# Per-pair table lookup counts: two looked-up features gathered for the first tile pair, with a split first id load and reordered start-up

A Trainium2 kernel in raw Bass, reviewed for correctness before it was run.

## The reference

~~~python
import numpy as np
import jax
import jax.numpy as jnp
def _softmax(x, axis=-1):
    return jax.nn.softmax(x, axis=axis)
def _gelu(x):
    return jax.nn.gelu(x, approximate=True)
def _silu(x):
    return jax.nn.silu(x)
def _sigmoid(x):
    return jax.nn.sigmoid(x)
def _layernorm(x, axis=-1, eps=1e-05):
    m = jnp.mean(x, axis=axis, keepdims=True)
    v = jnp.var(x, axis=axis, keepdims=True)
    return (x - m) / jnp.sqrt(v + eps)
def _scatter_add(tgt, idx, src, axis=0):
    return tgt.at[idx].add(src)
def _segment_sum(src, seg, n):
    return jax.ops.segment_sum(src, seg, n)
kernel_name = 'mk_dlrm_tower_d1_rec_r8_282c28'
def setup_inputs(seed: int=0):
    np.random.seed(seed)
    _w = jnp.asarray
    def _rec_inputs():
        import jax
        import jax.numpy as jnp
        _tk = jax.random.key(seed)
        ids = jnp.stack([jax.random.randint(jax.random.fold_in(_tk, 200 + f), (2048,), 0, v, jnp.int32) for f, v in enumerate([1250, 1250, 125000, 1000, 1000, 1000, 12500, 1250, 1000, 1250, 1000, 1000, 1250, 12500, 1250, 12500, 1000, 1250, 1000, 1250, 12500, 1000, 1000, 12500, 1250, 12500])], axis=1)
        tbl_0 = 0.05 * jax.random.normal(jax.random.fold_in(_tk, 500 + 0), (1250, 128), jnp.float32)
        tbl_1 = 0.05 * jax.random.normal(jax.random.fold_in(_tk, 500 + 1), (1250, 128), jnp.float32)
        tbl_2 = 0.05 * jax.random.normal(jax.random.fold_in(_tk, 500 + 2), (125000, 128), jnp.float32)
        tbl_3 = 0.05 * jax.random.normal(jax.random.fold_in(_tk, 500 + 3), (1000, 128), jnp.float32)
        tbl_4 = 0.05 * jax.random.normal(jax.random.fold_in(_tk, 500 + 4), (1000, 128), jnp.float32)
        tbl_5 = 0.05 * jax.random.normal(jax.random.fold_in(_tk, 500 + 5), (1000, 128), jnp.float32)
        tbl_6 = 0.05 * jax.random.normal(jax.random.fold_in(_tk, 500 + 6), (12500, 128), jnp.float32)
        tbl_7 = 0.05 * jax.random.normal(jax.random.fold_in(_tk, 500 + 7), (1250, 128), jnp.float32)
        tbl_8 = 0.05 * jax.random.normal(jax.random.fold_in(_tk, 500 + 8), (1000, 128), jnp.float32)
        tbl_9 = 0.05 * jax.random.normal(jax.random.fold_in(_tk, 500 + 9), (1250, 128), jnp.float32)
        tbl_10 = 0.05 * jax.random.normal(jax.random.fold_in(_tk, 500 + 10), (1000, 128), jnp.float32)
        tbl_11 = 0.05 * jax.random.normal(jax.random.fold_in(_tk, 500 + 11), (1000, 128), jnp.float32)
        tbl_12 = 0.05 * jax.random.normal(jax.random.fold_in(_tk, 500 + 12), (1250, 128), jnp.float32)
        tbl_13 = 0.05 * jax.random.normal(jax.random.fold_in(_tk, 500 + 13), (12500, 128), jnp.float32)
        tbl_14 = 0.05 * jax.random.normal(jax.random.fold_in(_tk, 500 + 14), (1250, 128), jnp.float32)
        tbl_15 = 0.05 * jax.random.normal(jax.random.fold_in(_tk, 500 + 15), (12500, 128), jnp.float32)
        tbl_16 = 0.05 * jax.random.normal(jax.random.fold_in(_tk, 500 + 16), (1000, 128), jnp.float32)
        tbl_17 = 0.05 * jax.random.normal(jax.random.fold_in(_tk, 500 + 17), (1250, 128), jnp.float32)
        tbl_18 = 0.05 * jax.random.normal(jax.random.fold_in(_tk, 500 + 18), (1000, 128), jnp.float32)
        tbl_19 = 0.05 * jax.random.normal(jax.random.fold_in(_tk, 500 + 19), (1250, 128), jnp.float32)
        tbl_20 = 0.05 * jax.random.normal(jax.random.fold_in(_tk, 500 + 20), (12500, 128), jnp.float32)
        tbl_21 = 0.05 * jax.random.normal(jax.random.fold_in(_tk, 500 + 21), (1000, 128), jnp.float32)
        tbl_22 = 0.05 * jax.random.normal(jax.random.fold_in(_tk, 500 + 22), (1000, 128), jnp.float32)
        tbl_23 = 0.05 * jax.random.normal(jax.random.fold_in(_tk, 500 + 23), (12500, 128), jnp.float32)
        tbl_24 = 0.05 * jax.random.normal(jax.random.fold_in(_tk, 500 + 24), (1250, 128), jnp.float32)
        tbl_25 = 0.05 * jax.random.normal(jax.random.fold_in(_tk, 500 + 25), (12500, 128), jnp.float32)
        _rk = jax.random.fold_in(_tk, 7)
        r_dense_features = -0.000292821 + 1.00034 * jax.random.normal(jax.random.fold_in(_rk, 101), (2048, 128), jnp.float32)
        W_top1 = 0.0405887 * jax.random.normal(jax.random.fold_in(_tk, 801), (607, 512), jnp.float32)
        W_top2 = 0.0441942 * jax.random.normal(jax.random.fold_in(_tk, 802), (512, 256), jnp.float32)
        W_top3 = 0.0625 * jax.random.normal(jax.random.fold_in(_tk, 803), (256, 1), jnp.float32)
        b_top1 = jnp.zeros((512,), jnp.float32)
        b_top2 = jnp.zeros((256,), jnp.float32)
        return (r_dense_features, ids, tbl_0, tbl_1, tbl_2, tbl_3, tbl_4, tbl_5, tbl_6, tbl_7, tbl_8, tbl_9, tbl_10, tbl_11, tbl_12, tbl_13, tbl_14, tbl_15, tbl_16, tbl_17, tbl_18, tbl_19, tbl_20, tbl_21, tbl_22, tbl_23, tbl_24, tbl_25, W_top1, b_top1, W_top2, b_top2, W_top3)
    r_dense_features, ids, tbl_0, tbl_1, tbl_2, tbl_3, tbl_4, tbl_5, tbl_6, tbl_7, tbl_8, tbl_9, tbl_10, tbl_11, tbl_12, tbl_13, tbl_14, tbl_15, tbl_16, tbl_17, tbl_18, tbl_19, tbl_20, tbl_21, tbl_22, tbl_23, tbl_24, tbl_25, W_top1, b_top1, W_top2, b_top2, W_top3 = _rec_inputs()
    def _L0_rec_setup():
        import jax, jax.numpy as jnp
        import numpy as np
        F = 26
        _TRIU_I, _TRIU_J = np.triu_indices(F + 1, k=1)
        key = jax.random.key(seed)
        k1, k2 = jax.random.split(key)
        B, D = (4096, 128)
        dense_features = jax.random.normal(k1, (B, D), dtype=jnp.float32)
        sparse_features = jax.random.normal(k2, (B, F, D), dtype=jnp.float32)
        return {'dense_features': dense_features, 'sparse_features': sparse_features}
    _L0_rec_all = _L0_rec_setup()
    _L0_rec_in = {k: v for k, v in _L0_rec_all.items() if k in ()}
    del _L0_rec_all
    return {'r_dense_features': r_dense_features, 'ids': ids, 'tbl_0': tbl_0, 'tbl_1': tbl_1, 'tbl_2': tbl_2, 'tbl_3': tbl_3, 'tbl_4': tbl_4, 'tbl_5': tbl_5, 'tbl_6': tbl_6, 'tbl_7': tbl_7, 'tbl_8': tbl_8, 'tbl_9': tbl_9, 'tbl_10': tbl_10, 'tbl_11': tbl_11, 'tbl_12': tbl_12, 'tbl_13': tbl_13, 'tbl_14': tbl_14, 'tbl_15': tbl_15, 'tbl_16': tbl_16, 'tbl_17': tbl_17, 'tbl_18': tbl_18, 'tbl_19': tbl_19, 'tbl_20': tbl_20, 'tbl_21': tbl_21, 'tbl_22': tbl_22, 'tbl_23': tbl_23, 'tbl_24': tbl_24, 'tbl_25': tbl_25, 'W_top1': W_top1, 'b_top1': b_top1, 'W_top2': W_top2, 'b_top2': b_top2, 'W_top3': W_top3}
def reference(r_dense_features, ids, tbl_0, tbl_1, tbl_2, tbl_3, tbl_4, tbl_5, tbl_6, tbl_7, tbl_8, tbl_9, tbl_10, tbl_11, tbl_12, tbl_13, tbl_14, tbl_15, tbl_16, tbl_17, tbl_18, tbl_19, tbl_20, tbl_21, tbl_22, tbl_23, tbl_24, tbl_25, W_top1, b_top1, W_top2, b_top2, W_top3):
    import jax
    import jax.numpy as jnp
    def _L0_rec_ref(dense_features, sparse_features):
        import jax, jax.numpy as jnp
        import numpy as np
        F = 26
        _TRIU_I, _TRIU_J = np.triu_indices(F + 1, k=1)
        combined = jnp.concatenate([dense_features[:, None, :], sparse_features], axis=1)
        interactions = jnp.einsum('bfd,bgd->bfg', combined, combined)
        interactions_flat = interactions[:, _TRIU_I, _TRIU_J]
        return jnp.concatenate([dense_features, interactions_flat], axis=1)
    e = jnp.stack([tbl_0[ids[:, 0]], tbl_1[ids[:, 1]], tbl_2[ids[:, 2]], tbl_3[ids[:, 3]], tbl_4[ids[:, 4]], tbl_5[ids[:, 5]], tbl_6[ids[:, 6]], tbl_7[ids[:, 7]], tbl_8[ids[:, 8]], tbl_9[ids[:, 9]], tbl_10[ids[:, 10]], tbl_11[ids[:, 11]], tbl_12[ids[:, 12]], tbl_13[ids[:, 13]], tbl_14[ids[:, 14]], tbl_15[ids[:, 15]], tbl_16[ids[:, 16]], tbl_17[ids[:, 17]], tbl_18[ids[:, 18]], tbl_19[ids[:, 19]], tbl_20[ids[:, 20]], tbl_21[ids[:, 21]], tbl_22[ids[:, 22]], tbl_23[ids[:, 23]], tbl_24[ids[:, 24]], tbl_25[ids[:, 25]]], axis=1)
    z = _L0_rec_ref(r_dense_features, e)
    z = z.reshape(z.shape[0], -1)
    h = jnp.concatenate([z, r_dense_features], axis=1)
    h = jnp.maximum(h @ W_top1 + b_top1, 0.0)
    h = jnp.maximum(h @ W_top2 + b_top2, 0.0)
    y = h @ W_top3
    return y
_drawn_inputs = setup_inputs
def setup_inputs(seed=0):
    import zlib
    import numpy as np
    out = dict(_drawn_inputs(seed))
    spreads = {'b_top1': (0.0, 0.1), 'b_top2': (0.0, 0.1)}
    factors = {}
    for name, (base, spread) in spreads.items():
        noise = np.random.default_rng([zlib.crc32(name.encode()), seed]).standard_normal(out[name].shape)
        drawn = base * np.exp(spread * noise) if base else spread * noise
        out[name] = jnp.asarray(drawn.astype(out[name].dtype))
    for name, factor in factors.items():
        out[name] = (out[name] * factor).astype(out[name].dtype)
    return out
~~~

## The kernel before

This version passed the check below.

~~~python
from contextlib import ExitStack
import numpy as np
import concourse.bass as bass
from concourse import mybir
F32 = mybir.dt.float32
F32R = mybir.dt.float32r
I16 = mybir.dt.int16
I32 = mybir.dt.int32
ALU = mybir.AluOpType
ACT = mybir.ActivationFunctionType
B, D, NF = 2048, 128, 27
NE = NF - 1
P = 128
TILES = B // P
SLOTS = 32
NJ = NF - 1
Q, G = 4, P // 4
N1, N2 = 512, 256
VOCAB = [1250, 1250, 125000, 1000, 1000, 1000, 12500, 1250, 1000, 1250, 1000, 1000, 1250, 12500, 1250,
         12500, 1000, 1250, 1000, 1250, 12500, 1000, 1000, 12500, 1250, 12500]
VS = 1000
VC = 8
VPAD = VC * P
NHOT = 10
PER_GROUP = 4
LOOKED = [f for f, v in enumerate(VOCAB) if v == VS][:NHOT]
FETCHED = [f for f in range(NE) if f not in LOOKED]
NFETCH = len(FETCHED)
SLOT_FEATURE = [0] + [f + 1 for f in FETCHED] + [f + 1 for f in LOOKED]
def groups_of(t):
    slots = list(range(1, 1 + NFETCH))
    return [slots[a:a + PER_GROUP] for a in range(0, NFETCH, PER_GROUP)]
GROUPS = [(t, slots) for t in range(TILES) for slots in groups_of(t)]
FIRST = [[t for t, _ in GROUPS].index(t) for t in range(TILES)] + [len(GROUPS)]
PLACES = 6
ROWS_AT = [16 * sum(len(s) for _, s in GROUPS[i % PLACES:i + 1:PLACES]) for i in range(len(GROUPS))]
STEP = NHOT // 2
RING = 2
XT = 4
XD = 4
WIDE = 2 * P
HALVES = 2
ROW = P * NF + SLOTS - NF
BG = G // HALVES
RECTS = []
_at = 0
for _s in range(0, NJ, 3):
    _c = min(3, NJ - _s)
    RECTS.append((_s, _c, min(_s + 3, NJ), _at))
    _at += _c * RECTS[-1][2]
PAIRS = _at
KP = -(-PAIRS // P)
K1, K2 = KP + 1, N1 // P
M1, M2 = N1 // P, N2 // P
LOADS = 5
BATCHES = [(t, t + 1) for t in range(0, TILES - 2, 2)] + [(TILES - 2,), (TILES - 1,)]
PARTS = [(0, 1), (2, 3)]
def pair_rows():
    rows = np.full(KP * P, -1, np.int64)
    for s, c, r, off in RECTS:
        for a in range(c):
            for i in range(r):
                j = s + a + 1
                if i < j:
                    x, y = sorted((SLOT_FEATURE[i], SLOT_FEATURE[j]))
                    rows[off + a * r + i] = D + x * NF - x * (x + 1) // 2 + y - x - 1
    return rows
def build(nc, dense_t, ids, ids_hot, tables, hot_tables, w1p, w1a, w1b, b1, w2, b2, w3, out):
    with ExitStack() as ctx:
        def sb(name, shape, dt=F32):
            return ctx.enter_context(nc.sbuf_tensor(name, shape, dt))
        def sem(name):
            return ctx.enter_context(nc.semaphore(name))
        ident = sb("ident", [P, P])
        ids_sb = sb("ids_sb", [P, TILES, NE], I32)
        ids_16 = sb("ids_16", [P, 2, NHOT, WIDE], I16)
        row_of = sb("row_of", [P, VC])
        emb = sb("emb", [P, PLACES, PER_GROUP, D])
        table_sb = sb("table_sb", [P, NHOT, 2, VC, D], F32R)
        onehot = sb("onehot", [P, RING, VC, WIDE], F32R)
        xt = sb("xt", [P, XT, ROW])
        late = sb("late", [P, NJ * SLOTS + KP * WIDE + M2 * WIDE])
        stage = late[:, 0:2 * VC * D].rearrange("p (k c d) -> p k c d", k=2, c=VC)
        turned = late[:, 0:NJ * SLOTS].rearrange("p (j g) -> p j g", j=NJ)
        pairs_t = late[:, NJ * SLOTS:NJ * SLOTS + KP * WIDE].rearrange("p (c s) -> p c s", c=KP)
        h2 = late[:, NJ * SLOTS + KP * WIDE:].rearrange("p (m s) -> p m s", m=M2)
        dense_sb = sb("dense_sb", [P, XD, WIDE])
        pairs = sb("pairs", [P, 2, KP * P])
        h1 = sb("h1", [P, M1, WIDE])
        y_sb = sb("y_sb", [1, WIDE])
        w1_sb = sb("w1_sb", [P, K1, N1])
        w1b_sb = h1[:, 0:N1 // WIDE, :].rearrange("p m s -> p (m s)")
        w2_sb = sb("w2_sb", [P, K2, N2])
        w3_sb = sb("w3_sb", [P, M2])
        b1_sb = sb("b1_sb", [P, M1])
        b2_sb = sb("b2_sb", [P, M2])
        p_fetch = ctx.enter_context(nc.psum_tensor("p_fetch", [P, 2, PER_GROUP, P], F32))
        p_hot = ctx.enter_context(nc.psum_tensor("p_hot", [P, 2, 512], F32))
        pgram = ctx.enter_context(nc.psum_tensor("pgram", [P, HALVES, 512], F32))
        pmix = ctx.enter_context(nc.psum_tensor("pmix", [P, 512], F32))
        ph1 = ctx.enter_context(nc.psum_tensor("ph1", [P, 512], F32))
        ppairs = pmix[:, 0:KP * P].rearrange("p (k s) -> p k s", k=KP)
        s_zero = sem("s_zero")
        s_ident = sem("s_ident")
        s_row_of = sem("s_row_of")
        s_pads = sem("s_pads")
        s_ids = [sem("s_ids_first"), sem("s_ids_rest")]
        s_ids_hot = [sem(f"s_ids_hot{k}") for k in range(2)]
        s_dense = [sem(f"s_dense{k}") for k in range(XD)]
        s_weights = sem("s_weights")
        s_w1ab = sem("s_w1ab")
        s_w1 = sem("s_w1")
        s_stage = [sem(f"s_stage{k}") for k in range(2)]
        s_high = sem("s_high")
        s_low = sem("s_low")
        s_hot = sem("s_hot")
        s_looked = sem("s_looked")
        s_rows = [sem(f"s_rows{k}") for k in range(PLACES)]
        s_turned = sem("s_turned")
        s_x_fetch = sem("s_x_fetch")
        s_x_hot = sem("s_x_hot")
        s_x_dense = sem("s_x_dense")
        s_gram = sem("s_gram")
        s_flip = sem("s_flip")
        s_pick = [sem("s_pick_dve"), sem("s_pick_act")]
        s_pp = sem("s_pp")
        s_pe = sem("s_pe")
        s_l1 = sem("s_l1")
        s_r1 = sem("s_r1")
        s_l2 = sem("s_l2")
        s_r2 = sem("s_r2")
        s_l3 = sem("s_l3")
        s_y = sem("s_y")
        s_out = sem("s_out")
        block = ctx.enter_context(nc.Block())
        def wait(eng, s, value):
            if value > 0:
                eng.wait_ge(s, value)
        def features(t, first, n):
            rows = xt[:, t % XT, 0:P * NF].rearrange("p (g q f) -> p q g f", q=Q, f=NF)
            return rows[:, :, :, first:first + n]
        def dense_of(t, n):
            return dense_sb[:, t // 2 % XD, t % 2 * P:t % 2 * P + n]
        def pairs_bank(t):
            return ppairs if t < TILES - 1 else p_fetch[:, len(GROUPS) % 2, 0:KP, :]
        last_ph1 = [p_hot[:, 1, 0:P], p_fetch[:, (len(GROUPS) - 1) % 2, 0, :], p_hot[:, 0, 0:P], ph1[:, 0:P]]
        last_ph2 = [pgram[:, m, 0:P] for m in range(M2)]
        def layer1_bank(b, part):
            return p_hot[:, 0, :] if part == 1 and b == len(BATCHES) - 2 else ph1
        def width(b):
            return P * len(BATCHES[b])
        @block.sync
        def _(sp):
            def load_ids_hot(k):
                if k >= 2:
                    sp.wait_ge(s_hot, NHOT * (k - 1))
                sp.dma_start(ids_16[:, k % 2, :, :].rearrange("p n s -> p (n s)"),
                             ids_hot[k:k + 1, :].partition_broadcast(P)).then_inc(s_ids_hot[k % 2], 16)
            def load_table(n):
                if n >= 2:
                    sp.wait_ge(s_low, n - 1)
                sp.dma_start(stage[:, n % 2, :, :],
                             hot_tables[n].rearrange("(p c) d -> p c d", c=VC)).then_inc(s_stage[n % 2], 16)
            def load_dense(k):
                if k >= XD:
                    sp.wait_ge(s_l1, 2 * (k - XD) + 2)
                    sp.wait_ge(s_x_dense, 2 * (k - XD) + 2)
                sp.dma_start(dense_sb[:, k % XD, :], dense_t[:, bass.ts(k, WIDE)]).then_inc(s_dense[k % XD], 16)
            def store(b):
                sp.wait_ge(s_y, b + 1)
                first = P * BATCHES[b][0]
                sp.dma_start(out[first:first + width(b), :].rearrange("s o -> o s"),
                             y_sb[:, 0:width(b)]).then_inc(s_out, 16)
            sp.dma_start(ids_sb[:, 0, :], ids[:, 0, :]).then_inc(s_ids[0], 16)
            load_ids_hot(0)
            load_table(0)
            load_table(1)
            sp.dma_start(ids_sb[:, 1:TILES, :], ids[:, 1:TILES, :]).then_inc(s_ids[1], 16)
            load_dense(0)
            sp.dma_start(w1_sb[:, KP, :], w1a).then_inc(s_w1ab, 16)
            sp.dma_start(w1b_sb, w1b).then_inc(s_w1ab, 16)
            for n in range(2, NHOT - 2):
                load_table(n)
            load_ids_hot(1)
            for n in range(NHOT - 2, NHOT):
                load_table(n)
            load_dense(1)
            load_dense(2)
            load_dense(3)
            loads = [(w1_sb[:, 0:KP, :], w1p.rearrange("(c p) n -> p c n", p=P)),
                     (w2_sb[:], w2.rearrange("(c p) n -> p c n", p=P)),
                     (w3_sb[:], w3), (b1_sb[:], b1), (b2_sb[:], b2)]
            assert len(loads) == LOADS
            for dst, src in loads:
                sp.dma_start(dst, src).then_inc(s_weights, 16)
            for k in range(2, TILES // 2):
                load_ids_hot(k)
                if k >= 4:
                    store(k - 4)
                    load_dense(k)
            for b in range(TILES // 2 - 4, len(BATCHES)):
                store(b)
            sp.wait_ge(s_out, 16 * len(BATCHES))
        @block.gpsimd
        def _(pool):
            pool.memset(ident[:], 0.0).then_inc(s_zero, 1)
            pool.iota(row_of[:], pattern=[[1, VC]], base=0, channel_multiplier=VC,
                      allow_small_or_imprecise_dtypes=True).then_inc(s_row_of, 1)
            pool.wait_ge(s_zero, 1)
            pool.affine_select(out=ident[:], in_=ident[:], compare_op=ALU.not_equal, fill=1.0, base=0,
                               pattern=[[-1, P]], channel_multiplier=1).then_inc(s_ident, 1)
            def gather(i):
                t, slots = GROUPS[i]
                if i >= PLACES:
                    pool.wait_ge(s_turned, i - PLACES + 1)
                for n, slot in enumerate(slots):
                    f = SLOT_FEATURE[slot] - 1
                    pool.indirect_dma_start(
                        out=emb[:, i % PLACES, n, :], out_offset=None, in_=tables[f],
                        in_offset=bass.IndirectOffsetOnAxis(ap=ids_sb[:, t, f:f + 1], axis=0),
                    ).then_inc(s_rows[i % PLACES], 16)
            pool.wait_ge(s_ids[0], 16)
            for i in range(FIRST[1]):
                gather(i)
            pool.wait_ge(s_ids[1], 16)
            for i in range(FIRST[1], len(GROUPS)):
                gather(i)
        @block.tensor
        def _(pe):
            def turn(t, g):
                i = FIRST[t] + g
                pe.wait_ge(s_rows[i % PLACES], ROWS_AT[i])
                wait(pe, s_x_fetch, i - 1)
                for n in range(len(GROUPS[i][1])):
                    last = pe.transpose(p_fetch[:, i % 2, n, :], emb[:, i % PLACES, n, :], ident[:])
                last.then_inc(s_turned, 1)
            def look(k, table):
                at = NHOT * k + table
                wait(pe, s_x_hot, at - 1)
                pe.wait_ge(s_hot, at + 1)
                for part in range(2):
                    if k == 0:
                        pe.wait_ge((s_high, s_low)[part], table + 1)
                    for v in range(VC):
                        last = pe.matmul(p_hot[:, at % 2, 0:WIDE], table_sb[:, table, part, v, :], onehot[:, at % RING, v, :],
                                         start=(part == 0 and v == 0), stop=(part == 1 and v == VC - 1))
                last.then_inc(s_looked, 1)
            def gram(t, half):
                if half == 0:
                    pe.wait_ge(s_x_fetch, FIRST[t + 1])
                    pe.wait_ge(s_x_hot, NHOT * (t // 2 + 1))
                    pe.wait_ge(s_x_dense, t + 1)
                wait(pe, s_flip, HALVES * (t - 1) + half + 1)
                for c in range(BG):
                    for q in range(Q):
                        first = ((half * BG + c) * Q + q) * NF
                        last = pe.matmul(pgram[SLOTS * q:SLOTS * q + SLOTS, half, c * NJ:c * NJ + NJ],
                                         xt[:, t % XT, first:first + SLOTS], xt[:, t % XT, first + 1:first + NF],
                                         start=True, stop=True)
                last.then_inc(s_gram, 1)
            def turn_pairs(t, b):
                for s in s_pick:
                    pe.wait_ge(s, t + 1)
                wait(pe, s_pe, t)
                if t < TILES - 1:
                    wait(pe, s_y, b)
                else:
                    pe.wait_ge(s_x_fetch, len(GROUPS))
                for c in range(KP):
                    last = pe.transpose(pairs_bank(t)[:, c, :], pairs[:, t % 2, bass.ts(c, P)], ident[:])
                last.then_inc(s_pp, 1)
            def layer1(b, part):
                n = width(b)
                pe.wait_ge(s_pe, BATCHES[b][-1] + 1)
                pe.wait_ge(s_x_dense, BATCHES[b][0] + 1)
                pe.wait_ge(s_dense[(BATCHES[b][0] // 2) % XD], 16 * ((BATCHES[b][0] // 2) // XD + 1))
                if b < len(BATCHES) - 2 or part == 0:
                    wait(pe, s_r1, 2 * b + part)
                else:
                    pe.wait_ge(s_x_hot, NHOT * (TILES // 2))
                if (b, part) == (0, 0):
                    pe.wait_ge(s_weights, 16 * LOADS)
                    pe.wait_ge(s_w1, 1)
                for at, m in enumerate(PARTS[part]):
                    for c in range(K1):
                        rhs = pairs_t[:, c, 0:n] if c < KP else dense_of(BATCHES[b][0], n)
                        last = pe.matmul(layer1_bank(b, part)[:, at * n:at * n + n], w1_sb[:, c, bass.ts(m, P)], rhs,
                                         start=(c == 0), stop=(c == K1 - 1))
                last.then_inc(s_l1, 1)
            def layer2(b):
                n = width(b)
                wait(pe, s_y, b)
                for m in range(M2):
                    for c in range(K2):
                        if m == 0 and c % 2 == 0:
                            pe.wait_ge(s_r1, 2 * b + c // 2 + 1)
                        last = pe.matmul(pmix[:, m * n:m * n + n], w2_sb[:, c, bass.ts(m, P)], h1[:, c, 0:n],
                                         start=(c == 0), stop=(c == K2 - 1))
                last.then_inc(s_l2, 1)
            def layer3(b):
                n = width(b)
                pe.wait_ge(s_r2, b + 1)
                for c in range(M2):
                    last = pe.matmul(pmix[0:1, 0:n], w3_sb[:, c:c + 1], h2[:, c, 0:n], start=(c == 0),
                                     stop=(c == M2 - 1))
                last.then_inc(s_l3, 1)
            def last_layer1_dense():
                pe.wait_ge(s_x_fetch, len(GROUPS))
                pe.wait_ge(s_x_hot, NHOT * (TILES // 2))
                pe.wait_ge(s_r1, 2 * len(BATCHES) - 2)
                for m in range(M1):
                    pe.matmul(last_ph1[m], w1_sb[:, KP, bass.ts(m, P)], dense_of(TILES - 1, P), start=True, stop=False)
            def last_layers():
                b = len(BATCHES) - 1
                pe.wait_ge(s_pe, TILES)
                for m in range(M1):
                    for c in range(KP):
                        last = pe.matmul(last_ph1[m], w1_sb[:, c, bass.ts(m, P)], pairs_t[:, c, 0:P], start=False,
                                         stop=(c == KP - 1))
                    last.then_inc(s_l1, 1)
                layer3(b - 1)
                for s in s_pick:
                    pe.wait_ge(s, TILES)
                for m in range(M2):
                    for c in range(K2):
                        if m == 0:
                            pe.wait_ge(s_r1, 2 * b + c + 1)
                        last = pe.matmul(last_ph2[m], w2_sb[:, c, bass.ts(m, P)], h1[:, c, 0:P], start=(c == 0),
                                         stop=(c == K2 - 1))
                    last.then_inc(s_l2, 1)
                pe.wait_ge(s_y, b)
                for c in range(M2):
                    pe.wait_ge(s_r2, b + c + 1)
                    last = pe.matmul(pmix[0:1, 0:P], w3_sb[:, c:c + 1], h2[:, c, 0:P], start=(c == 0), stop=(c == M2 - 1))
                last.then_inc(s_l3, 1)
            pe.wait_ge(s_ident, 1)
            for table in range(NHOT):
                look(0, table)
                if table % 2 == 1 and table // 2 < FIRST[1]:
                    turn(0, table // 2)
            pe.wait_ge(s_pads, 3)
            for t in range(1, TILES - 1):
                k = (t + 1) // 2
                if t % 2 == 1:
                    look(k, 0)
                    turn(t, 0)
                    gram(t - 1, 0)
                    look(k, 1)
                    turn(t, 1)
                    gram(t - 1, 1)
                    look(k, 2)
                    if t >= 3:
                        layer1((t - 3) // 2, 0)
                    turn(t, 2)
                    look(k, 3)
                    if t >= 3:
                        layer1((t - 3) // 2, 1)
                    turn(t, 3)
                    look(k, 4)
                else:
                    look(k, 5)
                    turn(t, 0)
                    gram(t - 1, 0)
                    look(k, 6)
                    turn(t, 1)
                    if t >= 4:
                        layer2(t // 2 - 2)
                    gram(t - 1, 1)
                    look(k, 7)
                    turn(t, 2)
                    if t >= 4:
                        layer3(t // 2 - 2)
                    look(k, 8)
                    turn_pairs(t - 2, t // 2 - 1)
                    turn(t, 3)
                    look(k, 9)
                    turn_pairs(t - 1, t // 2 - 1)
            t = TILES - 1
            pair, one, two = len(BATCHES) - 3, len(BATCHES) - 2, len(BATCHES) - 1
            turn(t, 0)
            gram(t - 1, 0)
            gram(t - 1, 1)
            layer1(pair, 0)
            turn(t, 1)
            layer1(pair, 1)
            turn(t, 2)
            layer2(pair)
            turn(t, 3)
            layer3(pair)
            turn_pairs(t - 1, one)
            gram(t, 0)
            gram(t, 1)
            layer1(one, 0)
            layer1(one, 1)
            turn_pairs(t, two)
            layer2(one)
            last_layer1_dense()
            last_layers()
        def pick(eng, copy, t, rects, engine):
            eng.wait_ge(s_flip, HALVES * (t + 1))
            wait(eng, s_pp, t - 1)
            for s, c, r, off in rects:
                last = copy(pairs[:, t % 2, off:off + c * r].rearrange("p (c r) -> p c r", c=c),
                            turned[:, s:s + c, 0:r])
            last.then_inc(s_pick[engine], 1)
        @block.vector
        def _(dve):
            def copy(dst, src):
                return dve.tensor_copy(dst, src)
            def low_part(n):
                dve.wait_ge(s_high, n + 1)
                dve.tensor_tensor(table_sb[:, n, 1, :, :], stage[:, n % 2, :, :],
                                  table_sb[:, n, 0, :, :].bitcast(F32), ALU.subtract).then_inc(s_low, 1)
            def make_hot(k, table):
                at = NHOT * k + table
                if table == 0:
                    dve.wait_ge(s_ids_hot[k % 2], 16 * (k // 2 + 1))
                wait(dve, s_looked, at - RING + 1)
                for v in range(VC):
                    last = dve.tensor_scalar(onehot[:, at % RING, v, :], ids_16[:, k % 2, table, :], row_of[:, v:v + 1],
                                             None, ALU.is_equal)
                last.then_inc(s_hot, 1)
            def make_hot_until(at, end):
                for n in range(at, min(end, NHOT * (TILES // 2))):
                    make_hot(n // NHOT, n % NHOT)
                return max(at, min(end, NHOT * (TILES // 2)))
            def flip(t):
                dve.wait_ge(s_gram, HALVES * (t + 1))
                for s in s_pick:
                    wait(dve, s, t)
                dve.transpose(turned.rearrange("p j (b c) -> p j b c", b=HALVES),
                              pgram[:, :, 0:BG * NJ].rearrange("p b (c j) -> p j b c", c=BG)).then_inc(s_flip, HALVES)
            def relu2(b):
                n = width(b)
                dve.wait_ge(s_l2, b + 1)
                wait(dve, s_l3, b)
                for m in range(M2):
                    last = dve.tensor_scalar(h2[:, m, 0:n], pmix[:, m * n:m * n + n], b2_sb[:, m:m + 1], 0.0,
                                             ALU.add, ALU.max)
                last.then_inc(s_r2, 1)
            def put_y(b):
                dve.wait_ge(s_l3, b + 1)
                wait(dve, s_out, 16 * b)
                copy(y_sb[:, 0:width(b)], pmix[0:1, 0:width(b)]).then_inc(s_y, 1)
            dve.memset(xt[:, :, P * NF:ROW], 0.0).then_inc(s_pads, 1)
            for k in range(2):
                dve.memset(pairs[:, k, PAIRS:KP * P], 0.0).then_inc(s_pads, 1)
            dve.wait_ge(s_row_of, 1)
            made = 0
            for n in range(NHOT):
                made = make_hot_until(made, n + 1)
                low_part(n)
            made = make_hot_until(made, NHOT + RING)
            dve.wait_ge(s_w1ab, 32)
            dve.tensor_tensor(w1_sb[:, KP, :], w1_sb[:, KP, :], w1b_sb, ALU.add).then_inc(s_w1, 1)
            for t in range(1, TILES):
                made = make_hot_until(made, made + 2)
                if t % 2 == 0 and t >= 4:
                    relu2(t // 2 - 2)
                flip(t - 1)
                pick(dve, copy, t - 1, RECTS[0::2], 0)
                if t % 2 == 0 and t >= 4:
                    put_y(t // 2 - 2)
                made = make_hot_until(made, made + STEP - 2)
            t = TILES - 1
            pair, one, two = len(BATCHES) - 3, len(BATCHES) - 2, len(BATCHES) - 1
            relu2(pair)
            put_y(pair)
            flip(t)
            pick(dve, copy, t, RECTS[0::2], 0)
            relu2(one)
            put_y(one)
            dve.wait_ge(s_l3, two)
            for m in range(M2):
                dve.wait_ge(s_l2, two + m + 1)
                dve.tensor_scalar(h2[:, m, 0:P], last_ph2[m], b2_sb[:, m:m + 1], 0.0, ALU.add, ALU.max).then_inc(s_r2, 1)
            put_y(two)
        @block.scalar
        def _(act):
            def copy(dst, src):
                return act.activation(dst, src, ACT.Copy)
            def high_part(n):
                act.wait_ge(s_stage[n % 2], 16 * (n // 2 + 1))
                copy(table_sb[:, n, 0, :, :], stage[:, n % 2, :, :]).then_inc(s_high, 1)
            def free_x(t):
                wait(act, s_gram, HALVES * (t - XT + 1))
            def copy_dense(t):
                if t % 2 == 0:
                    act.wait_ge(s_dense[t // 2 % XD], 16 * (t // 2 // XD + 1))
                free_x(t)
                copy(features(t, 0, 1)[:, :, :, 0], dense_sb[:, t // 2 % XD, bass.ts(t % 2, P)].rearrange("p (q g) -> p q g", q=Q)
                     ).then_inc(s_x_dense, 1)
            def copy_fetch(t, g):
                i = FIRST[t] + g
                act.wait_ge(s_turned, i + 1)
                if g == 0:
                    free_x(t)
                slots = GROUPS[i][1]
                copy(features(t, slots[0], len(slots)),
                     p_fetch[:, i % 2, 0:len(slots), :].rearrange("p f (q g) -> p q g f", q=Q)).then_inc(s_x_fetch, 1)
            def copy_hot(k, table):
                at = NHOT * k + table
                act.wait_ge(s_looked, at + 1)
                if table == 0:
                    free_x(2 * k + 1)
                t = 2 * k % XT
                rows = xt[:, t:t + 2, 0:P * NF].rearrange("p t (g q f) -> p t q g f", q=Q, f=NF)
                copy(rows[:, :, :, :, 1 + NFETCH + table],
                     p_hot[:, at % 2, 0:WIDE].rearrange("p (t q g) -> p t q g", t=2, q=Q)).then_inc(s_x_hot, 1)
            def copy_pairs(t):
                act.wait_ge(s_pp, t + 1)
                b = [t in tiles for tiles in BATCHES].index(True)
                wait(act, s_l1, 2 * b)
                at = P * (t - BATCHES[b][0])
                copy(pairs_t[:, :, at:at + P], pairs_bank(t)).then_inc(s_pe, 1)
            def relu1(b, part):
                n = width(b)
                act.wait_ge(s_l1, 2 * b + part + 1)
                wait(act, s_l2, b)
                for at, m in enumerate(PARTS[part]):
                    last = act.activation(h1[:, m, 0:n], layer1_bank(b, part)[:, at * n:at * n + n], ACT.Relu,
                                          bias=b1_sb[:, m:m + 1])
                last.then_inc(s_r1, 1)
            high_part(0)
            for table in range(NHOT):
                if table + 1 < NHOT:
                    high_part(table + 1)
                copy_hot(0, table)
                if table % 2 == 1 and table // 2 < FIRST[1]:
                    copy_fetch(0, table // 2)
            copy_dense(0)
            copy_dense(1)
            for t in range(1, TILES - 1):
                k = (t + 1) // 2
                if t % 2 == 1:
                    copy_hot(k, 0)
                    copy_fetch(t, 0)
                    copy_hot(k, 1)
                    copy_fetch(t, 1)
                    copy_hot(k, 2)
                    copy_dense(t + 1)
                    pick(act, copy, t - 1, RECTS[1::2], 1)
                    if t >= 3:
                        relu1((t - 3) // 2, 0)
                    copy_fetch(t, 2)
                    copy_hot(k, 3)
                    if t >= 3:
                        relu1((t - 3) // 2, 1)
                    copy_fetch(t, 3)
                    copy_hot(k, 4)
                else:
                    copy_hot(k, 5)
                    copy_fetch(t, 0)
                    copy_hot(k, 6)
                    copy_fetch(t, 1)
                    copy_dense(t + 1)
                    copy_hot(k, 7)
                    copy_fetch(t, 2)
                    pick(act, copy, t - 1, RECTS[1::2], 1)
                    copy_hot(k, 8)
                    copy_pairs(t - 2)
                    copy_fetch(t, 3)
                    copy_hot(k, 9)
                    copy_pairs(t - 1)
            t = TILES - 1
            pair, one, two = len(BATCHES) - 3, len(BATCHES) - 2, len(BATCHES) - 1
            copy_fetch(t, 0)
            pick(act, copy, t - 1, RECTS[1::2], 1)
            relu1(pair, 0)
            copy_fetch(t, 1)
            relu1(pair, 1)
            copy_fetch(t, 2)
            copy_fetch(t, 3)
            copy_pairs(t - 1)
            pick(act, copy, t, RECTS[1::2], 1)
            relu1(one, 0)
            relu1(one, 1)
            copy_pairs(t)
            act.wait_ge(s_l2, two)
            for m in range(M1):
                act.wait_ge(s_l1, 2 * two + m + 1)
                act.activation(h1[:, m, 0:P], last_ph1[m], ACT.Relu, bias=b1_sb[:, m:m + 1]).then_inc(s_r1, 1)
def kernel(**inputs):
    import concourse.bacc as bacc
    from concourse.bass_utils import run_bass_kernel_spmd
    w1 = np.asarray(inputs["W_top1"])
    rows = pair_rows()
    w1p = np.zeros((KP * P, N1), w1.dtype)
    w1p[rows >= 0] = w1[rows[rows >= 0]]
    ids = np.asarray(inputs["ids"])
    arrays = {
        "dense_t": np.asarray(inputs["r_dense_features"]).T,
        "ids": ids.reshape(TILES, P, NE).transpose(1, 0, 2),
        "ids_hot": ids[:, LOOKED].astype(np.int16).reshape(TILES // 2, WIDE, NHOT).transpose(0, 2, 1)
                   .reshape(TILES // 2, NHOT * WIDE),
        **{f"tbl_{f}": inputs[f"tbl_{f}"] for f in FETCHED},
        **{f"tbl_{f}": np.pad(np.asarray(inputs[f"tbl_{f}"]), ((0, VPAD - VS), (0, 0))) for f in LOOKED},
        "w1p": w1p, "w1a": w1[0:D], "w1b": w1[w1.shape[0] - D:],
        "b1": np.asarray(inputs["b_top1"]).reshape(M1, P).T,
        "w2": inputs["W_top2"], "b2": np.asarray(inputs["b_top2"]).reshape(M2, P).T,
        "w3": np.asarray(inputs["W_top3"]).reshape(M2, P).T,
    }
    arrays = {n: np.ascontiguousarray(a) for n, a in arrays.items()}
    nc = bacc.Bacc("TRN2", target_bir_lowering=False, num_devices=1)
    aps = {n: nc.dram_tensor(n, a.shape, mybir.dt.from_np(a.dtype), kind="ExternalInput").ap()
           for n, a in arrays.items()}
    out = nc.dram_tensor("out", (B, 1), F32, kind="ExternalOutput").ap()
    build(nc, aps["dense_t"], aps["ids"], aps["ids_hot"], {f: aps[f"tbl_{f}"] for f in range(NE)},
          [aps[f"tbl_{f}"] for f in LOOKED], aps["w1p"], aps["w1a"], aps["w1b"], aps["b1"], aps["w2"], aps["b2"],
          aps["w3"], out)
    return run_bass_kernel_spmd(nc, [arrays], core_ids=[0]).results[0]["out"]
~~~

## The change

The start of the kernel waits on ten vocabulary tables being loaded, split into high and low parts and used by the first pair of tiles. The change lets the first pair look up only eight tables by one-hot matmul and fetch the other two features by indirect DMA, as a fifth group of two slots for tiles 0 and 1. Tables 8 and 9 then need to be ready only for pair 1, so their low parts move behind the first one-hots of that pair. The first id broadcast is also split, so that one-hot building can begin after two rows of ids have arrived.

~~~diff
--- before.py
+++ after.py
@@ -26,16 +26,20 @@
 LOOKED = [f for f, v in enumerate(VOCAB) if v == VS][:NHOT]
 FETCHED = [f for f in range(NE) if f not in LOOKED]
 NFETCH = len(FETCHED)
 SLOT_FEATURE = [0] + [f + 1 for f in FETCHED] + [f + 1 for f in LOOKED]
+PER_PAIR = [8] + [NHOT] * (TILES // 2 - 1)
 def groups_of(t):
     slots = list(range(1, 1 + NFETCH))
-    return [slots[a:a + PER_GROUP] for a in range(0, NFETCH, PER_GROUP)]
+    groups = [slots[a:a + PER_GROUP] for a in range(0, NFETCH, PER_GROUP)]
+    extra = list(range(1 + NFETCH + PER_PAIR[t // 2], NF))
+    return groups + [extra[a:a + PER_GROUP] for a in range(0, len(extra), PER_GROUP)]
 GROUPS = [(t, slots) for t in range(TILES) for slots in groups_of(t)]
 FIRST = [[t for t, _ in GROUPS].index(t) for t in range(TILES)] + [len(GROUPS)]
 PLACES = 6
 ROWS_AT = [16 * sum(len(s) for _, s in GROUPS[i % PLACES:i + 1:PLACES]) for i in range(len(GROUPS))]
 STEP = NHOT // 2
+LOOK_AT = [sum(PER_PAIR[:k]) for k in range(TILES // 2 + 1)]
 RING = 2
 XT = 4
 XD = 4
 WIDE = 2 * P
@@ -104,8 +108,9 @@
         s_ident = sem("s_ident")
         s_row_of = sem("s_row_of")
         s_pads = sem("s_pads")
         s_ids = [sem("s_ids_first"), sem("s_ids_rest")]
+        s_ids_begin = sem("s_ids_begin")
         s_ids_hot = [sem(f"s_ids_hot{k}") for k in range(2)]
         s_dense = [sem(f"s_dense{k}") for k in range(XD)]
         s_weights = sem("s_weights")
         s_w1ab = sem("s_w1ab")
@@ -152,11 +157,14 @@
         @block.sync
         def _(sp):
             def load_ids_hot(k):
                 if k >= 2:
-                    sp.wait_ge(s_hot, NHOT * (k - 1))
+                    sp.wait_ge(s_hot, LOOK_AT[k - 1])
                 sp.dma_start(ids_16[:, k % 2, :, :].rearrange("p n s -> p (n s)"),
                              ids_hot[k:k + 1, :].partition_broadcast(P)).then_inc(s_ids_hot[k % 2], 16)
+            def load_first_ids_hot(first, n):
+                return sp.dma_start(ids_16[:, 0, first:first + n, :].rearrange("p n s -> p (n s)"),
+                                    ids_hot[0:1, first * WIDE:(first + n) * WIDE].partition_broadcast(P))
             def load_table(n):
                 if n >= 2:
                     sp.wait_ge(s_low, n - 1)
                 sp.dma_start(stage[:, n % 2, :, :],
@@ -171,10 +179,11 @@
                 first = P * BATCHES[b][0]
                 sp.dma_start(out[first:first + width(b), :].rearrange("s o -> o s"),
                              y_sb[:, 0:width(b)]).then_inc(s_out, 16)
             sp.dma_start(ids_sb[:, 0, :], ids[:, 0, :]).then_inc(s_ids[0], 16)
-            load_ids_hot(0)
+            load_first_ids_hot(0, 2).then_inc(s_ids_begin, 16)
             load_table(0)
+            load_first_ids_hot(2, NHOT - 2).then_inc(s_ids_hot[0], 16)
             load_table(1)
             sp.dma_start(ids_sb[:, 1:TILES, :], ids[:, 1:TILES, :]).then_inc(s_ids[1], 16)
             load_dense(0)
             sp.dma_start(w1_sb[:, KP, :], w1a).then_inc(s_w1ab, 16)
@@ -234,22 +243,22 @@
                 for n in range(len(GROUPS[i][1])):
                     last = pe.transpose(p_fetch[:, i % 2, n, :], emb[:, i % PLACES, n, :], ident[:])
                 last.then_inc(s_turned, 1)
             def look(k, table):
-                at = NHOT * k + table
+                at = LOOK_AT[k] + table
                 wait(pe, s_x_hot, at - 1)
                 pe.wait_ge(s_hot, at + 1)
                 for part in range(2):
-                    if k == 0:
+                    if k == 0 or k == 1 and table >= PER_PAIR[0]:
                         pe.wait_ge((s_high, s_low)[part], table + 1)
                     for v in range(VC):
                         last = pe.matmul(p_hot[:, at % 2, 0:WIDE], table_sb[:, table, part, v, :], onehot[:, at % RING, v, :],
                                          start=(part == 0 and v == 0), stop=(part == 1 and v == VC - 1))
                 last.then_inc(s_looked, 1)
             def gram(t, half):
                 if half == 0:
                     pe.wait_ge(s_x_fetch, FIRST[t + 1])
-                    pe.wait_ge(s_x_hot, NHOT * (t // 2 + 1))
+                    pe.wait_ge(s_x_hot, LOOK_AT[t // 2 + 1])
                     pe.wait_ge(s_x_dense, t + 1)
                 wait(pe, s_flip, HALVES * (t - 1) + half + 1)
                 for c in range(BG):
                     for q in range(Q):
@@ -276,9 +285,9 @@
                 pe.wait_ge(s_dense[(BATCHES[b][0] // 2) % XD], 16 * ((BATCHES[b][0] // 2) // XD + 1))
                 if b < len(BATCHES) - 2 or part == 0:
                     wait(pe, s_r1, 2 * b + part)
                 else:
-                    pe.wait_ge(s_x_hot, NHOT * (TILES // 2))
+                    pe.wait_ge(s_x_hot, LOOK_AT[-1])
                 if (b, part) == (0, 0):
                     pe.wait_ge(s_weights, 16 * LOADS)
                     pe.wait_ge(s_w1, 1)
                 for at, m in enumerate(PARTS[part]):
@@ -305,9 +314,9 @@
                                      stop=(c == M2 - 1))
                 last.then_inc(s_l3, 1)
             def last_layer1_dense():
                 pe.wait_ge(s_x_fetch, len(GROUPS))
-                pe.wait_ge(s_x_hot, NHOT * (TILES // 2))
+                pe.wait_ge(s_x_hot, LOOK_AT[-1])
                 pe.wait_ge(s_r1, 2 * len(BATCHES) - 2)
                 for m in range(M1):
                     pe.matmul(last_ph1[m], w1_sb[:, KP, bass.ts(m, P)], dense_of(TILES - 1, P), start=True, stop=False)
             def last_layers():
@@ -333,12 +342,14 @@
                     pe.wait_ge(s_r2, b + c + 1)
                     last = pe.matmul(pmix[0:1, 0:P], w3_sb[:, c:c + 1], h2[:, c, 0:P], start=(c == 0), stop=(c == M2 - 1))
                 last.then_inc(s_l3, 1)
             pe.wait_ge(s_ident, 1)
-            for table in range(NHOT):
+            for table in range(PER_PAIR[0]):
                 look(0, table)
-                if table % 2 == 1 and table // 2 < FIRST[1]:
+                if table % 2 == 1:
                     turn(0, table // 2)
+            for g in range(PER_PAIR[0] // 2, FIRST[1]):
+                turn(0, g)
             pe.wait_ge(s_pads, 3)
             for t in range(1, TILES - 1):
                 k = (t + 1) // 2
                 if t % 2 == 1:
@@ -356,8 +367,10 @@
                     if t >= 3:
                         layer1((t - 3) // 2, 1)
                     turn(t, 3)
                     look(k, 4)
+                    for g in range(4, FIRST[t + 1] - FIRST[t]):
+                        turn(t, g)
                 else:
                     look(k, 5)
                     turn(t, 0)
                     gram(t - 1, 0)
@@ -411,20 +424,23 @@
                 dve.wait_ge(s_high, n + 1)
                 dve.tensor_tensor(table_sb[:, n, 1, :, :], stage[:, n % 2, :, :],
                                   table_sb[:, n, 0, :, :].bitcast(F32), ALU.subtract).then_inc(s_low, 1)
             def make_hot(k, table):
-                at = NHOT * k + table
-                if table == 0:
+                at = LOOK_AT[k] + table
+                if (k, table) == (0, 0):
+                    dve.wait_ge(s_ids_begin, 16)
+                elif (k, table) == (0, 2) or k > 0 and table == 0:
                     dve.wait_ge(s_ids_hot[k % 2], 16 * (k // 2 + 1))
                 wait(dve, s_looked, at - RING + 1)
                 for v in range(VC):
                     last = dve.tensor_scalar(onehot[:, at % RING, v, :], ids_16[:, k % 2, table, :], row_of[:, v:v + 1],
                                              None, ALU.is_equal)
                 last.then_inc(s_hot, 1)
             def make_hot_until(at, end):
-                for n in range(at, min(end, NHOT * (TILES // 2))):
-                    make_hot(n // NHOT, n % NHOT)
-                return max(at, min(end, NHOT * (TILES // 2)))
+                for n in range(at, min(end, LOOK_AT[-1])):
+                    k = [n < a for a in LOOK_AT].index(True) - 1
+                    make_hot(k, n - LOOK_AT[k])
+                return max(at, min(end, LOOK_AT[-1]))
             def flip(t):
                 dve.wait_ge(s_gram, HALVES * (t + 1))
                 for s in s_pick:
                     wait(dve, s, t)
@@ -446,12 +462,14 @@
             for k in range(2):
                 dve.memset(pairs[:, k, PAIRS:KP * P], 0.0).then_inc(s_pads, 1)
             dve.wait_ge(s_row_of, 1)
             made = 0
-            for n in range(NHOT):
+            for n in range(PER_PAIR[0]):
                 made = make_hot_until(made, n + 1)
                 low_part(n)
-            made = make_hot_until(made, NHOT + RING)
+            made = make_hot_until(made, PER_PAIR[0] + RING)
+            for n in range(PER_PAIR[0], NHOT):
+                low_part(n)
             dve.wait_ge(s_w1ab, 32)
             dve.tensor_tensor(w1_sb[:, KP, :], w1_sb[:, KP, :], w1b_sb, ALU.add).then_inc(s_w1, 1)
             for t in range(1, TILES):
                 made = make_hot_until(made, made + 2)
@@ -498,9 +516,9 @@
                 slots = GROUPS[i][1]
                 copy(features(t, slots[0], len(slots)),
                      p_fetch[:, i % 2, 0:len(slots), :].rearrange("p f (q g) -> p q g f", q=Q)).then_inc(s_x_fetch, 1)
             def copy_hot(k, table):
-                at = NHOT * k + table
+                at = LOOK_AT[k] + table
                 act.wait_ge(s_looked, at + 1)
                 if table == 0:
                     free_x(2 * k + 1)
                 t = 2 * k % XT
@@ -524,11 +542,14 @@
             high_part(0)
             for table in range(NHOT):
                 if table + 1 < NHOT:
                     high_part(table + 1)
-                copy_hot(0, table)
-                if table % 2 == 1 and table // 2 < FIRST[1]:
-                    copy_fetch(0, table // 2)
+                if table < PER_PAIR[0]:
+                    copy_hot(0, table)
+                    if table % 2 == 1:
+                        copy_fetch(0, table // 2)
+            for g in range(PER_PAIR[0] // 2, FIRST[1]):
+                copy_fetch(0, g)
             copy_dense(0)
             copy_dense(1)
             for t in range(1, TILES - 1):
                 k = (t + 1) // 2
@@ -547,8 +568,10 @@
                     if t >= 3:
                         relu1((t - 3) // 2, 1)
                     copy_fetch(t, 3)
                     copy_hot(k, 4)
+                    for g in range(4, FIRST[t + 1] - FIRST[t]):
+                        copy_fetch(t, g)
                 else:
                     copy_hot(k, 5)
                     copy_fetch(t, 0)
                     copy_hot(k, 6)
~~~

## The check

The check is the build for the chip, then a run in the instruction-level simulator with its race detector on. The run must end, and the outputs must be finite and agree with the reference within bounds. The ways it can end:

A. it passes
B. a data race: two accesses to the same memory (SBUF, PSUM or DRAM) that nothing orders, a PSUM bank conflict among them
C. a semaphore race: a wait that different increments can meet, or an increment or clear that is not ordered with a wait and can change what the wait sees
D. deadlock or hang: instructions wait on each other for ever, whether the build finds the cycle, the simulator stops, or the run times out
E. NaN or inf turns up in an output or on the way
F. wrong values: finite, but they differ from the reference by more than the check allows
G. a read of memory that was never written or still holds another tile's data, or an access out of bounds
H. the build refuses the kernel: no space, an operand or instruction that the hardware rules do not allow, or a check of the builder such as low-precision accumulation
I. the chip stops the program with an error

## The review, before the run

**Numbers.** `PER_PAIR` is [8, 10, ..., 10], so `LOOK_AT` is [0, 8, 18, ..., 78]. Tiles 0 and 1 have five groups, and `FIRST` is 0, 5, 10, 14, ..., 62, 66. The extra slots are 25 and 26. `SLOT_FEATURE` maps them to `LOOKED[8]` and `LOOKED[9]`, the same columns that `1 + NFETCH + table` uses for tables 8 and 9. Their padded 1024-row tables are in `tables`, and ids stay below 1000.

**Gather ring.** `ROWS_AT` sums real group lengths. Place 4 sees 32 after i=4 and 96 after i=10, which matches the two plus four DMAs. Reuse waits on `s_turned >= i - PLACES + 1`. PE turns and ACT copies both go in group order: (0,4) comes before tile 1, and (1,4) follows `look(1,4)` on PE and `copy_hot(1,4)` on ACT. Bank `i % 2` is guarded by `s_x_fetch >= i - 1`. `len(GROUPS)` goes from 64 to 66, so the tail's bank parity holds.

**One-hot counts.** `make_hot_until` maps n=8 to (1,0) and n=77 to (7,9). DVE leaves start-up with `made` = 10, two ahead of PE's next look at 8. That is the same lead as before (12 against 10), so later trips keep their relative order. The last look is at=77, still bank 1, and the tail waits for `LOOK_AT[-1]` = 78, which is the total of `s_x_hot`.

**Id buffer.** Rows 0-1 signal `s_ids_begin`. Rows 2-9 give `s_ids_hot[0]` its 16, awaited at (0,2). Pair 2 brings it to 32. That reload waits for `s_hot >= 8`, which implies that both first loads landed and all pair-0 reads finished.

**Tables 8 and 9.** `k == 1 and table >= PER_PAIR[0]` makes PE wait for `s_high` and `s_low` at 9 and 10. Later pairs are covered by PE order.

**Deadlock at start-up.**
- One-hot 8 needs `load_ids_hot(1)`, which SP issues after `load_table(7)` (`s_low >= 6`) and before `load_table(8)`.
- One-hot 9 needs `look(0,7)`, which needs `s_low >= 8` and `s_x_hot >= 6`. DVE and ACT have both passed those points.
- `high_part(9)` needs `load_table(9)`, which waits for `s_low >= 8`, already given by `low_part(7)`.
- `gram(0,0)` waits for `s_x_fetch` 5, `s_x_hot` 8 and `s_x_dense` 1. ACT supplies all three without needing later PE work. No cycle is found.

**Least trusted: the `late` alias.** `turned` is late[0:832] and lies on `stage[:, 0]`, late[0:1024], which `low_part(8)` reads. Before, `gram(0)` needed all ten lookups, so `s_gram` carried `s_low >= 10` into `flip(0)`. Now it carries only `s_low >= 8`. What orders the read of `low_part(8)` before the write of `flip(0)` is DVE program order, with `low_part(9)`, the w1 add and sixteen one-hot instructions between them. This is a write after a read on one in-order engine, not the read after write that the Trainium skill's VectorE page warns about. A detector that demands a semaphore even here would report it.

The cross-engine cases close:
- ACT's `high_part(8)` read and the table-8 DMA reach `flip(0)` through `s_high >= 9`.
- `copy_pairs(0)` writes over stage 1 only after DVE's `pick(0)`, which follows `low_part(9)`. The kernel already relies on a last increment covering earlier DVE instructions, as in `make_hot`.
- `relu2(0)` over the tail of stage 1 follows `look(1,9)`, which waited for `s_low` 10.

**Other.** Columns 25-26 of tiles 0 and 1 are written before `gram`. Their reuse by pair 2 waits in `free_x(5)` for `s_gram >= 4`. Gathered rows are plain fp32, so precision does not drop. The sliced broadcast uses the operand form that already built.

A 0.73, B 0.13, C 0.02, D 0.05, E 0.01, F 0.03, G 0.01, H 0.02, I 0.00.
Forecast: A

## The result

The version failed with a data race.

~~~text
RaceCondition: Single-core race (core 0)
WRITE(late) without proper synchronization with prior op READ(late) which is DVE instruction #92, but this WRITE is only synchronized with DVE instructions through #91.
Prior Instruction I-5487 : DVE TensorTensor wait:S[s_high]>=9 out=[dt.float32r@table_sb_set+17408:[[20480, 128], [1, 1024]]] in=[dt.float32@late_set:[[2112, 128], [1, 1024]], dt.float32@table_sb_set+16384:[[20480, 128], [1, 1024]]] op=AluOpType.subtract  update:S[s_low]++1
Current Instruction I-5511 : DVE StreamTranspose out=[dt.float32@late_set:[[2112, 128], [1, 832]]] in=[dt.float32@pgram_set:[[1024, 128], [1, 26], [512, 2], [26, 16]]]  update:S[s_flip]+=2
~~~

## The repair

A later version passed the same check. Against the failing version:

~~~diff
--- before.py
+++ after.py
@@ -441,6 +441,8 @@
                     make_hot(k, n - LOOK_AT[k])
                 return max(at, min(end, LOOK_AT[-1]))
             def flip(t):
+                if t == 0:
+                    dve.wait_ge(s_low, NHOT)
                 dve.wait_ge(s_gram, HALVES * (t + 1))
                 for s in s_pick:
                     wait(dve, s, t)
~~~

## Why

The unordered pair is `low_part(8)` and `flip(0)`, both on VectorE. `stage` and `turned` are two views of `late`. `stage[:, 0]` is columns 0 to 1023 and `turned` is columns 0 to 831, since `NJ * SLOTS` is 26 × 32.

The message identifies the reader. `wait:S[s_high]>=9` is `n + 1` with n = 8. The output offset 17408 is table 8 (8 × 2048) plus 1024 for the low part. The input at offset 0 of `late` is `stage[:, 0]`. The writer is the transpose of `pgram` into columns 0 to 831 that adds 2 to `s_flip`. The first such transpose after `low_part(8)` is `flip(0)`.

The instruction numbers can be counted out, with separate waits not counted:
- The three memsets are #1 to #3.
- Eight rounds of eight `tensor_scalar` and one `low_part` end at #75, which is `low_part(7)`.
- `made = make_hot_until(made, PER_PAIR[0] + RING)` builds one-hots 8 and 9, #76 to #91.
- The new loop `for n in range(PER_PAIR[0], NHOT): low_part(n)` gives #92 and #93.
- The w1 add is #94, one-hots 10 and 11 are #95 to #110, and `flip(0)` is #111.

The newest VectorE completion that `flip(0)` can infer is #91. One-hot 11 waits for `s_looked >= 10`, which `look(1, 1)` raises. That lookup waited for `s_hot >= 10`, raised by #91. The wait `s_gram >= 2` adds nothing newer. On TensorE, `gram(0, 1)` follows `look(1, 1)` and precedes `look(1, 2)`, the first lookup to need a later one-hot. Lookups up to that point need `s_low` only up to 8. Nothing before `flip(0)` tells VectorE that #92 has finished, and the message says exactly that: "only synchronized with DVE instructions through #91".

In the earlier version the pair was ordered. Pair 0 looked up all ten tables, `look(0, 9)` waited for `s_low >= 10`, and `gram(0)` followed it on TensorE, so `s_gram` carried the completion of both low parts to `flip(0)`. Pair 0 now stops at eight tables, which removed that edge, and `low_part(8)` now comes after one-hot 9, so the chain through `s_hot` does not cover it either.

The repair is two lines in `flip`: `if t == 0:` and `dve.wait_ge(s_low, NHOT)`. `NHOT` is 10, so `flip(0)` waits until #92 and #93 have signalled completion. Both precede it in VectorE order, so this wait cannot close a cycle. Later flips need no such wait, because `stage` is not read again and they follow this wait on the same engine. This is a real completion edge that restores the order the old lookup chain gave, so it is a cure and does not merely hide the report. The repaired version passed.

For the reported pair a wait for 9 would carry #92. `low_part(9)` reads columns 1024 to 2047, which `flip(0)` does not touch. That smaller value was not run.

The repair leaves the split id load, `LOOK_AT`, the extra gather group and the table 8 and 9 waits on TensorE as they were, so none of them had to change for the check to pass. The evidence does not settle whether the overlap could ever produce a wrong value; the run shows only the detector's report.

## On a chip

Harm on a chip looks unlikely: eighteen VectorE instructions, #93 to #110, stand between the read and the write in one in-order queue. The Trainium skill's VectorE page measured stale data for a read after a write with no wait between two consecutive instructions, and one intervening instruction removed it. It reports no measurement of a write after a read between separate instructions, so safety here is inferred.

## The review in hindsight

The review found the exact pair under "Least trusted: the `late` alias" and stated that `s_gram` now carries only `s_low >= 8`. It then chose A. The step that went wrong is resting on this: "What orders the read of `low_part(8)` before the write of `flip(0)` is DVE program order". It assumed, without checking, that the detector accepts program order for a write after a read on one engine, although it also wrote that a stricter detector "would report it".

The kernel itself pointed the other way. `flip` runs `for s in s_pick: wait(dve, s, t)`, and `s_pick[0]` is raised by VectorE's own `pick`, which reads `turned`. That is the same hazard, a VectorE read followed by a VectorE transpose over the same bytes, and the code guards it with VectorE's own semaphore. Counting completions up to #91 would then have shown `low_part(8)` to be one instruction beyond what was covered.

The other closures, including counts, gather ring, id buffer and deadlock, agree with the repaired version passing unchanged in those places.

## What to carry to other kernels

When work is moved later on an engine, list every wait chain that used to carry its completion, and find the newest instruction that each later user of the same bytes can still infer to be finished. Aliased buffers need this most, because the next writer may have relied on a chain that ran through an unrelated consumer. In this run the race detector did not accept program order on VectorE as ordering between a read and a later overwrite; a completion wait, here on the engine's own semaphore, satisfied it.
